# A change to a kernel

A Trainium2 kernel in raw Bass. Each change is traced through the code before it is run; then its result is given, and at the end why.

## The inputs

From the reference program:

~~~python
kernel_name = 'mk_adaln_ffn_d1_seqx_r2_c54201'
_drawn_inputs = setup_inputs
def setup_inputs(seed: int=0):
    np.random.seed(seed)
    _w = jnp.asarray
    def _rec_inputs():
        import jax
        import jax.numpy as jnp
        _rk = jax.random.key(seed)
        x = -0.000125 + 0.9999 * jax.random.normal(jax.random.fold_in(_rk, 1), (8, 512, 1024), jnp.float32)
        _lenS = 512 - jax.random.randint(jax.random.fold_in(_rk, 7), (8,), 0, max(1, 512 // 4) + 1, jnp.int32)
        _lenS2 = 512 - jax.random.randint(jax.random.fold_in(_rk, 8), (8,), 0, max(1, 512 // 4) + 1, jnp.int32)
        cond_2048 = 0.000782532 + 0.100527 * jax.random.normal(jax.random.fold_in(_rk, 11), (8, 1024), jnp.float32)
        return (x, cond_2048)
    x, cond_2048 = _rec_inputs()
    def _L0_cond_setup():
        import jax, jax.numpy as jnp
        import numpy as np
        key = jax.random.key(seed)
        k1, k2, k3 = jax.random.split(key, 3)
        B, L, D, K = (4, 2048, 1024, 4)
        x = jax.random.normal(k1, (B, L, D), dtype=jnp.float32)
        w = jax.random.normal(k2, (K, 1, D), dtype=jnp.float32) * 0.1
        b = jax.random.normal(k3, (D,), dtype=jnp.float32) * 0.1
        return {'x': x, 'w': w, 'b': b}
    _L0_cond_all = _L0_cond_setup()
    _L0_cond_in = {k: v for k, v in _L0_cond_all.items() if k in ('b',)}
    del _L0_cond_all
    def _L0_ffn_setup():
        import jax, jax.numpy as jnp
        import numpy as np
        B, S, H, E = (2, 2048, 1024, 8)
        key = jax.random.key(seed)
        k1, k2, k3 = jax.random.split(key, 3)
        x = jax.random.normal(k1, (B, S, H), dtype=jnp.float32)
        w_router = jax.random.normal(k2, (E, H), dtype=jnp.float32) * (1.0 / np.sqrt(H))
        w_experts = jax.random.normal(k3, (E, H, H), dtype=jnp.float32) * (1.0 / np.sqrt(H))
        return {'x': x, 'w_router': w_router, 'w_experts': w_experts}
    _L0_ffn_all = _L0_ffn_setup()
    _L0_ffn_in = {k: v for k, v in _L0_ffn_all.items() if k in ('w_router', 'w_experts')}
    del _L0_ffn_all
    return {'x': x, 'cond_2048': cond_2048, 'L0_cond_b': _L0_cond_in['b'], 'L0_ffn_w_router': _L0_ffn_in['w_router'], 'L0_ffn_w_experts': _L0_ffn_in['w_experts']}
def setup_inputs(seed=0):
    import zlib
    import numpy as np
    out = dict(_drawn_inputs(seed))
    spreads = {}
    factors = {}
    for name, (base, spread) in spreads.items():
        noise = np.random.default_rng([zlib.crc32(name.encode()), seed]).standard_normal(out[name].shape)
        drawn = base * np.exp(spread * noise) if base else spread * noise
        out[name] = jnp.asarray(drawn.astype(out[name].dtype))
    for name, factor in factors.items():
        out[name] = (out[name] * factor).astype(out[name].dtype)
    return out
~~~

## The kernel

This version passes the check below. Parts that the changes do not touch are left out, as marked.

~~~python
from contextlib import ExitStack
import numpy as np
import concourse.bass as bass
from concourse import mybir
ALU = mybir.AluOpType
ACT = mybir.ActivationFunctionType
AX = mybir.AxisListType
F32 = mybir.dt.float32
F32R = mybir.dt.float32r
BF16 = mybir.dt.bfloat16
I32 = mybir.dt.int32
U32 = mybir.dt.uint32
P = 128
BATCH, SEQ, H, TAPS, EXPERTS = 8, 512, 1024, 8, 8
TOKENS = BATCH * SEQ
HC = H // P
GROUP = 2
GROUPS = BATCH // GROUP
GT = GROUP * SEQ
TPG = GT // P
TILES = TOKENS // P
HALF = 512
QUARTER = H // 4
PIECE = QUARTER // HC
# ... lines 25 to 31 stand in the diff
SUB = P // (2 * CH)
STEPS = SEQ // PHASES
X_LEN = GROUP * (SEQ + PHASES)
X_PE_LEN = SUB * 2 * GROUP * STEPS
PE_UNITS = GROUPS * N_PE
DVE_UNITS = GROUPS * N_DVE
PE_RING = 3
DVE_RING = 4
# ... lines 40 to 48 stand in the diff
    return g * N_DVE + c - N_PE
def seeded_by_act(m):
    return m > 0 and m % 2 == 0
def tap_order():
    order, done, marks = [], {}, 0
    for pair in range(0, DVE_UNITS, 2):
        last = {m: done.get(m - PRE_RING) for m in (pair, pair + 1)}
        for k in (FIRST_TAP, *range(FIRST_TAP)):
            for m in (pair, pair + 1):
                if k == FIRST_TAP and seeded_by_act(m):
                    continue
                order.append((m, k, last[m]))
                marks += GROUP if k == LAST_TAP else 1
# ... lines 62 to 66 left out
PAIR = 2 * TAPS
NEXT = PAIR - 1
LAST = GROUPS - 1
FIRST = LAST * GT // EXPERTS // P
# ... lines 71 to 76 left out
ID_COPIES = 16
ROW = H + ID_COPIES
C_IDENT = 0
C_CHANNEL = P
C_PHASE = C_CHANNEL + CH
C_ONES = C_PHASE + PHASES
# ... lines 83 to 90 left out
C_BIAS = C_TAPS + N_DVE * TAPS
C_ROUTER = C_BIAS + N_DVE
C_BIAS_V = C_ROUTER
N_CONST = C_BIAS_V + N_PE * SUB
PAIRS = PHASES * EXPERTS
WINDOW = 2 * PAIRS - EXPERTS
def constants(conv_w, conv_b, router):
    c = np.zeros((P, N_CONST + 2 * P + N_DVE * WINDOW), np.float32)
    e, p = np.arange(EXPERTS), np.arange(P)
    c[:, C_IDENT:C_IDENT + P] = np.eye(P)
    c[:, C_CHANNEL:C_CHANNEL + CH] = p[:, None] % CH == np.arange(CH)
    c[:, C_PHASE:C_PHASE + PHASES] = p[:, None] // CH % PHASES == np.arange(PHASES)
# ... lines 103 to 107 left out
    c[:, C_SPLIT:C_SPLIT + TILES] = P * np.arange(TILES)
    c[:, C_SLOT:C_SLOT + SLOTS] = np.arange(SLOTS)
    tile = np.arange(TILES)
    c[:, C_TOKEN:C_TOKEN + TILES] = tile // TPG * GT + tile % TPG + PHASES * p[:, None]
    c[:, C_TAPS:C_BIAS] = conv_w[:, N_PE * P:].reshape(TAPS, N_DVE, P).transpose(2, 1, 0).reshape(P, -1)
    c[:, C_BIAS:C_ROUTER] = conv_b[N_PE * P:].reshape(N_DVE, P).transpose(1, 0)
    windows = c[:, N_CONST + 2 * P:].reshape(P, N_DVE, WINDOW)
    windows[:, :, PAIRS - EXPERTS:PAIRS] = router[:, N_PE * P:].reshape(EXPERTS, N_DVE, P).transpose(2, 1, 0)
    c[:, C_BIAS_V:N_CONST] = by_channel(conv_b).reshape(P, -1)
    c[:, N_CONST:N_CONST + P] = np.triu(np.ones((P, P)), 1)
    c[:, N_CONST + P:N_CONST + 2 * P] = 1.0
    return c
def lay_out_x(x):
    v = x.reshape(GROUPS, GROUP, SEQ, H)
    steps = v[..., :N_PE * P].reshape(GROUPS, GROUP, STEPS, PHASES, N_PE, SUB, 2, CH).transpose(0, 4, 3, 7, 5, 6, 1, 2)
    pe = np.zeros((GROUPS, N_PE, 2, PHASES, CH, SUB, 2, GROUP, STEPS), x.dtype)
    pe[:, :, 0, ..., 1:] = steps[..., :-1]
    pe[:, :, 1] = steps
    dve = np.zeros((GROUPS, N_DVE, P, GROUP, SEQ + PHASES), x.dtype)
    dve[..., PHASES:] = v[..., N_PE * P:].reshape(GROUPS, GROUP, SEQ, N_DVE, P).transpose(0, 3, 4, 1, 2)
    return pe.reshape(GROUPS, N_PE, P, X_PE_LEN), dve.reshape(GROUPS, N_DVE, P, X_LEN)
def lay_out_bands(w):
    out = np.zeros((2 * PHASES, CH, N_PE, SUB, 2, PHASES), w.dtype)
    v = w[:, :N_PE * P].reshape(TAPS, N_PE, SUB, 2, CH)
    for r in range(2 * PHASES):
        for j in range(PHASES):
            k = r - PHASES - j + TAPS - 1
# ... lines 135 to 149 stand in the diff
            return ctx.enter_context(nc.sbuf_tensor(name, shape, dt))
        def over(name, shape, at, dt=F32):
            return nc.alloc_sbuf_tensor_at(name, shape, dt, offset=at)
        def sem(name):
            return ctx.enter_context(nc.semaphore(name))
        y_sorted = nc.dram_tensor("y_sorted", [ROWS, ROW], F32, kind="Internal").ap()
        KB = 1024
        w_at = -(-nc.sbuf_base // 32) * 32
        w_sb = sb("w_sb", [P, 2 * HC * H], F32R)
        slot_at = w_at + 64 * KB
        ys = sb("ys", [P, 2, RING, HC, P], F32R)
        y_blk = sb("y_blk", [P, RING, 4, HC, PIECE])
        x_row = sb("x_row", [P, RING, H])
        sb("row_ends0", [P, TPG * ID_COPIES])
        raw_at = slot_at + 4 * TPG * ROW
        w_raw = sb("w_raw", [P, HC, H])
        sb("row_ends1", [P, TPG * ID_COPIES])
        x_at = raw_at + 4 * TPG * ROW
        x_all = sb("x_all", [P, PE_RING + DVE_RING, X_LEN])
        y_pre = sb("y_pre", [P, PRE_RING, GT])
        y_all = sb("y_all", [P, HC, GT])
# ... lines 171 to 190 stand in the diff
        empty_row = stage[1][:, TPG - 1, :]
        cst = sb("cst", [P, N_CONST])
        warm = sb("warm", [P, 2])
        before = sb("before", [P, 2 * P], BF16)
        token = sb("token", [P, TILES], I32)
        top = sb("top", [P, TPG])
        pick = sb("pick", [P, TPG, EXPERTS])
        chosen = sb("chosen", [P, TPG, EXPERTS], BF16)
        place = sb("place", [P, TPG + 1, EXPERTS])
        pos = sb("pos", [P, TPG])
        pos_i = sb("pos_i", [P, GROUPS, TPG], I32)
        per = sb("per", [P, 12, EXPERTS])
# ... lines 203 to 213 left out
        def const(at, n=EXPERTS):
            return cst[:, at:at + n]
        taps = const(C_TAPS, N_DVE * TAPS).rearrange("p (c k) -> p c k", c=N_DVE)
        bias = const(C_BIAS, N_DVE)
        bias_v = const(C_BIAS_V, N_PE * SUB).rearrange("p (c s) -> p c s", c=N_PE)
        def x_pe(n):
            return x_wide[n % PE_RING][:, :].rearrange("p (s a n) -> p s a n", s=SUB, a=2)
        def x_dve(m):
            return x_all[:, PE_RING + m % DVE_RING, :].rearrange("p (b t) -> p b t", b=GROUP)
        def y_tile(c, q):
            return y_all[:, c, q * P:(q + 1) * P]
        def rows_of(g):
            return stage[g % 2]
        ps = ctx.enter_context(nc.psum_tensor("ps", [P, 8, HALF], F32))
        out_ps = [ps[:, 2 * k:2 * k + 2, :].rearrange("p a n -> p (a n)") for k in range(RING)]
        turn_ps = [ps[:, 5 + h, :] for h in range(TURN_RING)]
        part_ps = ps[:, 4, 0:P]
        logit_ps = ps[:, 4, P:P + PAIRS]
        rank_ps = ps[:, 4, P + PAIRS:P + PAIRS + (TPG + 1) * EXPERTS].rearrange("p (t e) -> p t e", t=TPG + 1)
# ... lines 233 to 239 stand in the diff
        warm_zero = sem("warm_zero")
        bands_ready = sem("bands_ready")
        bands_act = sem("bands_act")
        router_ready = sem("router_ready")
        before_ready = sem("before_ready")
        token_ready = sem("token_ready")
        no_token_ready = sem("no_token_ready")
        x_in = [sem(f"x_in{s}") for s in range(PE_RING + DVE_RING)]
        conv_mm = sem("conv_mm")
        seeded = sem("seeded")
        conv_out = sem("conv_out")
        taps_done = sem("taps_done")
        logit_done = sem("logit_done")
# ... lines 253 to 262 left out
        ids_written = sem("ids_written")
# ... lines 264 to 286 left out
            for q in range(4):
                queue.dma_start(y_blk[32 * q:32 * q + 32, k, :, :, :].rearrange("p t m f -> p t (m f)"),
                                src[:, q]).then_inc(y_got[k], 16)
        block = ctx.enter_context(nc.Block(no_gpsimd_drain=True))
        @block.sync
        def _(sp):
            def load_pe(n):
                if n >= PE_RING:
                    sp.wait_ge(conv_mm, n - PE_RING + 1)
                sp.dma_start(x_wide[n % PE_RING][:, :], x_p[n // N_PE, n % N_PE]).then_inc(x_in[n % PE_RING], 16)
            def load_dve(m):
                if m >= DVE_RING:
# ... lines 299 to 307 stand in the diff
            def load_first(n):
                row = sp.value_load(lead_i[0:1, n:n + 1], min_val=0, max_val=ROWS - P)
                load_y(sp, row, n)
            def load_raw(e, c):
                src = experts[bass.ds(e, 1), :, c, :].rearrange("e p f -> (e p) f")
                sp.dma_start(w_raw[:, c, :], src).then_inc(raw_in[c], 16)
            sp.dma_start(band_v[:, :, :, :, :], conv_v).then_inc(band_in, 16)
            load_pe(0)
            load_dve(0)
            load_pe(1)
# ... lines 318 to 325 stand in the diff
            sp.dma_start(count_f[:, :], consts[:, N_CONST:N_CONST + 2 * P]).then_inc(count_in, 16)
            sp.dma_start(router_p[:, :, :].rearrange("p c n -> p (c n)"), consts[:, N_CONST + 2 * P:]).then_inc(windows_in, 16)
# ... lines 328 to 334 stand in the diff
            sp.wait_ge(first_known, 1)
            e = sp.value_load(one_i[0:1, 0:1], min_val=0, max_val=EXPERTS - 1)
            sp.wait_ge(taps_done, TAPS_DONE[DVE_UNITS - 2])
            load_lead(e, LEAD_ORDER[0])
            sp.wait_ge(y_out[0], 2 * TPG * 16)
            sp.wait_ge(y_out[1], TPG * 16)
            load_first(0)
            sp.wait_ge(taps_done, TAPS_DONE[DVE_UNITS - 1])
            for c in LEAD_ORDER[1:4]:
                load_lead(e, c)
            load_first(1)
            sp.wait_ge(conv_mm, PE_UNITS)
            for c in LEAD_ORDER[4:]:
                load_lead(e, c)
            sp.wait_ge(y_got[FIRST % RING], (FIRST // RING + 1) * 64)
            sp.wait_ge(y_got[(FIRST + 1) % RING], ((FIRST + 1) // RING + 1) * 64)
            sp.wait_ge(y_out[1], 2 * TPG * 16)
            sp.wait_ge(table_ready, 1)
            loads = sp.value_load(one_i[0:1, 1:2], min_val=0, max_val=EXPERTS - 1)
            with sp.Fori(0, EXPERTS - 1) as n:
                with sp.If(n < loads):
                    e = sp.value_load(load_i[0:1, bass.ds(n, 1)], min_val=0, max_val=EXPERTS - 1)
                    for c in range(HC):
                        sp.wait_ge(w_split, n * HC + (c + 1))
                        load_raw(e, c)
        @block.scalar
        def _(act):
            act.dma_start(cst[:, :], consts[:, 0:N_CONST]).then_inc(const_in, 16)
# ... lines 363 to 365 left out
            def spread_router(j):
                return nc.scalar.activation(router_d[:, :, :, j * EXPERTS:(j + 1) * EXPERTS].rearrange("p c s e -> p (c s) e"),
                                            router_w[:, :, :, :].rearrange("p c s e -> p (c s) e"), ACT.Identity,
                                            scale=const(C_PHASE + j, 1))
            def copy_conv(g, c):
                n = g * N_PE + c
                if g:
                    act.wait_ge(logit_done, nth_turn(g - 1, c) + 1)
                act.wait_ge(conv_mm, n + 1)
                for q in range(SUB):
                    cp = nc.scalar.activation(y_tile(c, q), conv_ps(n, q), ACT.Identity,
                                              bias=bias_v[:, c, q:q + 1])
                cp.then_inc(conv_out, 1)
            def seed(m):
                act.wait_ge(x_in[PE_RING + m % DVE_RING], (m // DVE_RING + 1) * 16)
                if m >= PRE_RING:
                    act.wait_ge(taps_done, TAPS_DONE[m - PRE_RING])
                c = m % N_DVE
                nc.scalar.activation(y_pre[:, m % PRE_RING, :].rearrange("p (b t) -> p b t", b=GROUP), x_dve(m)[:, :, PHASES:],
                                     ACT.Identity, bias=bias[:, c:c + 1], scale=taps[:, c, FIRST_TAP:FIRST_TAP + 1]
                                     ).then_inc(seeded, 1)
            def copy_rows(g, c):
                n = nth_turn(g, c)
                if g == 1 and n == g * HC:
                    act.wait_ge(before_ready, 1)
                    act.wait_ge(no_token_out, EXPERTS * 16)
                if g == 2 and n == g * HC:
                    act.wait_ge(y_out[0], TPG * 16)
                if g == LAST and n == g * HC:
                    act.wait_ge(y_out[1], TPG * 16)
                for h in range(2):
                    act.wait_ge(turned, n * 2 + h + 1)
                    tp = turn_ps[(n * 2 + h) % TURN_RING]
                    if c < N_PE:
                        to = rows_of(g)[:, :, c * P + h * (P // 2):c * P + (h + 1) * (P // 2)].rearrange("p j (q i) -> p q j i", i=CH)
                        cp = nc.scalar.copy(to, tp.rearrange("p (q j i) -> p q j i", q=SUB, j=PHASES))
                    else:
                        cp = nc.scalar.copy(rows_of(g)[:, 4 * h:4 * h + 4, c * P:(c + 1) * P],
                                            tp.rearrange("p (j n) -> p j n", j=TPG // 2))
                    cp.then_inc(turn_copied, 1)
            def copy_parts(g):
                if g:
                    act.wait_ge(logits_ready, g)
                act.wait_ge(logit_done, (g + 1) * HC)
                nc.scalar.copy(parts[:, :], part_ps).then_inc(part_copied, 1)
            def high(n, c):
# ... lines 412 to 418 stand in the diff
            def lead_row(t):
                return act.value_load(lead_i[0:1, t:t + 1], min_val=0, max_val=ROWS - P)
            def slot_row(t):
                return act.value_load(tab_i[0:1, 0, bass.ds(t, 1)], min_val=0, max_val=ROWS - P)
            def high_y(t, k):
                act.wait_ge(y_blocks, t + 1)
                nc.scalar.copy(ys[:, HI, k, :, :].rearrange("p c s -> p (c s)"),
                               y_cols[k][:, :, :].rearrange("p c s -> p (c s)")).then_inc(ys_hi, 1)
            def high_w(t):
                new = act.value_load(tab_i[0:1, 2, bass.ds(t, 1)], min_val=0, max_val=1)
                with act.If(new == 1):
                    nth = act.value_load(tab_i[0:1, 1, bass.ds(t, 1)], min_val=1, max_val=EXPERTS - 1)
                    for c in range(HC):
                        act.wait_ge(gemm_chunk, (t - 1) * HC + (c + 1))
                        high(nth, c)
            def spread_taps(c, i):
                return nc.scalar.activation(bands[:, c, :, :, :].rearrange("p s a (j i) -> p (s a j) i", i=CH)[:, :, i],
# ... lines 436 to 444 stand in the diff
                sp_ = spread_router(j)
            sp_.then_inc(router_ready, 1)
            copy_conv(0, 1)
            for g in range(LAST):
                copy_conv(g, 2)
                if g == 0:
                    seed(2)
                    copy_rows(g, 0)
# ... lines 453 to 491 stand in the diff
            for c in LEAD_ORDER[2:6]:
                high_lead(c)
            load_y(act, lead_row(2), 0)
            for c in LEAD_ORDER[6:]:
                high_lead(c)
            high_y(1, 1)
            high_y(2, 0)
            act.wait_ge(first_table, 1)
            act.wait_ge(y_out[1], 2 * TPG * 16)
            load_y(act, slot_row(FIRST), FIRST % RING)
            load_y(act, slot_row(FIRST + 1), (FIRST + 1) % RING)
            high_y(FIRST, FIRST % RING)
# ... lines 504 to 517 left out
        @block.vector
        def _(dve):
            V = nc.vector
            V.memset(warm[:, :], 0.0).then_inc(warm_zero, 1)
            V.memset(warm_rows[:, :], 0.0).then_inc(warm_zero, 1)
            dve.wait_ge(band_in, 16)
            dve.wait_ge(const_in, 16)
            def spread_taps(c, a, b):
                n = 2 * (b - a)
                V.tensor_tensor(bands[:, c, a:b, :, :].rearrange("p s a (j i) -> p (s a) j i", i=CH),
                                band_v[:, c, a:b, :, :].rearrange("p s a j -> p (s a) j").unsqueeze(3).to_broadcast(
                                    [P, n, PHASES, CH]),
                                const(C_CHANNEL, CH).unsqueeze(1).unsqueeze(1).to_broadcast([P, n, PHASES, CH]),
# ... lines 531 to 537 stand in the diff
                    c = m % N_DVE
                    y = y_pre[:, m % PRE_RING, :].rearrange("p (b t) -> p b t", b=GROUP)
                    tap = taps[:, c, k:k + 1]
                    if last is not None:
                        dve.wait_ge(taps_done, last)
                    if k == 0 and seeded_by_act(m):
                        dve.wait_ge(seeded, m // 2)
                    if k == FIRST_TAP:
                        dve.wait_ge(x_in[PE_RING + m % DVE_RING], (m // DVE_RING + 1) * 16)
                        V.tensor_scalar(y, x_dve(m)[:, :, PHASES:], tap, bias[:, c:c + 1], ALU.mult, ALU.add).then_inc(taps_done, 1)
                        continue
                    if k < LAST_TAP:
                        V.scalar_tensor_tensor(out=y, in0=x_dve(m)[:, :, k + 1:k + 1 + SEQ], scalar=tap, in1=y, op0=ALU.mult,
                                               op1=ALU.add).then_inc(taps_done, 1)
                        continue
                    if m >= N_DVE:
                        dve.wait_ge(logit_done, nth_turn(m // N_DVE - 1, N_PE + c) + 1)
                    for b in range(GROUP):
                        by_phase = y_all[:, N_PE + c, :].rearrange("p (j b t) -> p b t j", j=PHASES, b=GROUP)[:, b]
                        V.scalar_tensor_tensor(out=by_phase,
                                               in0=x_dve(m)[:, b, k + 1:k + 1 + SEQ].rearrange("p (t j) -> p t j", j=PHASES),
                                               scalar=tap, in1=y[:, b, :].rearrange("p (t j) -> p t j", j=PHASES),
                                               op0=ALU.mult, op1=ALU.add).then_inc(taps_done, 1)
                at[0] += n
# ... lines 562 to 566 left out
            def choose(g):
                logits = logit_ps.rearrange("p (t e) -> p t e", t=TPG)
                def per_token(a):
                    return a.unsqueeze(2).to_broadcast([P, TPG, EXPERTS])
                def per_tile(a):
                    return a.unsqueeze(1).to_broadcast([P, TPG, EXPERTS])
                dve.wait_ge(logits_ready, g + 1)
                step(V.tensor_reduce(top[:, :], logits, AX.X, ALU.max))
                step(V.tensor_tensor(pick[:, :, :], logits, per_token(top[:, :]), ALU.is_equal))
                step(V.tensor_tensor(pick[:, :, :], pick[:, :, :], per_tile(const(C_FIRST)), ALU.mult))
                step(V.tensor_reduce(top[:, :], pick[:, :, :], AX.X, ALU.max))
                step(V.tensor_scalar(top[:, :], top[:, :], 1.0, None, ALU.max))
                V.tensor_tensor(chosen[:, :, :], per_token(top[:, :]), per_tile(const(C_FIRST)), ALU.is_equal
                                ).then_inc(chosen_ready, 1)
            base = per[:, 0, :]
            def place_rows(g):
                dve.wait_ge(ranked, g + 1)
                dve.wait_ge(chosen_ready, g + 1)
                start = const(C_BASE) if g == 0 else base
                step(V.tensor_tensor(place[:, :, :], rank_ps, start.unsqueeze(1).to_broadcast([P, TPG + 1, EXPERTS]), ALU.add))
                step(V.tensor_tensor(pick[:, :, :], place[:, 0:TPG, :], chosen[:, :, :], ALU.mult))
                step(V.tensor_reduce(pos[:, :], pick[:, :, :], AX.X, ALU.add))
                V.tensor_copy(pos_i[:, g, :], pos[:, :]).then_inc(pos_ready, 1)
                step(V.tensor_copy(base, place[:, TPG, :]))
# ... lines 591 to 679 left out
                                y_cols[k][:, :, :].rearrange("p c s -> p (c s)"),
                                ys[:, HI, k, :, :].rearrange("p c s -> p (c s)").bitcast(F32), ALU.subtract).then_inc(ys_lo, 1)
            def residual(t, k, nth_of_ring):
                dve.wait_ge(gemm_chunk, (t + 1) * HC)
                dve.wait_ge(x_got[k], nth_of_ring * 16)
                V.tensor_tensor(x_row[:, k, :], out_ps[k], x_row[:, k, :], ALU.add).then_inc(res_done, 1)
            def residual_third():
                dve.wait_ge(gemm_chunk, 3 * HC)
                dve.wait_ge(third_got, 16)
                V.tensor_tensor(x_third[:, :], out_ps[0], x_third[:, :], ALU.add).then_inc(res_done, 1)
            def low_w(t):
                new = dve.value_load(tab_i[0:1, 2, bass.ds(t, 1)], min_val=0, max_val=1)
                with dve.If(new == 1):
# ... lines 693 to 716 stand in the diff
            low_lead(0, LEAD_ORDER[0])
            dve.wait_ge(logit_done, nth_turn(LAST, N_PE - 1) + 1)
            low_lead(1, LEAD_ORDER[1])
            low_y(0, 0)
            low_lead(2, LEAD_ORDER[2])
            turn_blocks(1, 1, 1)
            low_lead(3, LEAD_ORDER[3])
            choose(LAST)
            low_lead(4, LEAD_ORDER[4])
            place_rows(LAST)
            for n in range(5, HC):
                low_lead(n, LEAD_ORDER[n])
            low_y(1, 1)
# ... lines 730 to 749 left out
                        t = i * RING + (LOOP + k)
                        o = (LOOP + k + 1) % RING
                        turn_blocks(t + 1, o, i + ((LOOP + k + 1) // RING + 1))
                        residual(t - 1, o, i + 2)
                        low_y(t + 1, o)
                        low_w(t + 1)
            with dve.If(last < full):
                residual(last * RING + (LOOP + 1), (LOOP + 1) % RING, last + 3)
        @block.tensor
        def _(pe):
            def conv(g, c, between=None):
                n = g * N_PE + c
# ... lines 762 to 773 stand in the diff
                for q in range(SUB):
                    if n == 0 and q == SUB // 2:
                        pe.wait_ge(bands_ready, 2)
                    if between and q == SUB // 2:
                        between(g - 1)
                    for a in range(2):
                        mm = nc.tensor.matmul(conv_ps(n, q)[a * (P // 2):(a + 1) * (P // 2), :], bands[:, c, q, a, :],
                                              x_pe(n)[:, q, a, :], start=True, stop=True, skip_group_check=True)
                mm.then_inc(conv_mm, 1)
            def wait_chunk(g, c):
                if c < N_PE:
                    pe.wait_ge(conv_out, g * N_PE + c + 1)
                else:
                    pe.wait_ge(taps_done, TAPS_DONE[dve_unit(g, c)])
            def logit(c, q):
                h = q % 2
                if c < N_PE:
                    weights = router_d[:, c, q, :]
                else:
                    weights = router_p[:, c - N_PE, PAIRS - EXPERTS - q * EXPERTS:2 * PAIRS - EXPERTS - q * EXPERTS]
                return nc.tensor.matmul(part_ps[h * PAIRS:(h + 1) * PAIRS, :], weights, y_tile(c, q),
                                        start=(c == TURN_ORDER[0] and q < 2), stop=(c == TURN_ORDER[-1] and q >= SUB - 2),
                                        skip_group_check=True)
            def turn_and_logits(g, c):
                n = nth_turn(g, c)
                wait_chunk(g, c)
                for h in range(2):
                    half = n * 2 + h
                    if half >= TURN_RING:
                        pe.wait_ge(turn_copied, half - TURN_RING + 1)
                    for q in range(4):
                        tr = nc.tensor.transpose(turn_ps[half % TURN_RING][:, q * P:(q + 1) * P], y_tile(c, 4 * h + q), ident)
                    tr.then_inc(turned, 1)
                if g and n == g * HC:
                    pe.wait_ge(pos_ready, g)
                if g == 0 and c == N_PE:
                    pe.wait_ge(windows_in, 16)
                for q in range(SUB):
                    mm = logit(c, q)
                mm.then_inc(logit_done, 1)
            def finish_logits(g):
                pe.wait_ge(part_copied, g + 1)
                nc.tensor.matmul(logit_ps, parts[:, :], ident[:, 0:PAIRS], start=True, stop=False, skip_group_check=True)
                nc.tensor.matmul(logit_ps, parts[:, :], ident[:, PAIRS:], start=False, stop=True, skip_group_check=True
                                 ).then_inc(logits_ready, 1)
            def rank(g):
# ... lines 820 to 822 left out
                                 skip_group_check=True)
                for t in range(TPG):
                    mm = nc.tensor.matmul(rank_ps[:, t + 1:, :], before[:, P:],
                                          chosen[:, t, :].unsqueeze(1).to_broadcast([P, TPG - t, EXPERTS]),
                                          start=False, stop=(t == TPG - 1), skip_group_check=True)
                mm.then_inc(ranked, 1)
            pe.wait_ge(warm_zero, 2)
            for _ in range(WARM_MM):
                nc.tensor.matmul(turn_ps[0], warm_rows[:, 0:P], warm_rows[:, :], start=True, stop=True)
            pe.wait_ge(const_in, 16)
            conv(0, 0)
            conv(0, 1)
# ... lines 835 to 844 stand in the diff
                    turn_and_logits(g, 0)
# ... lines 846 to 871 stand in the diff
                if not (isinstance(t, int) and t < RING):
                    pe.wait_ge(res_done, t - 1)
                chunks = LEAD_ORDER if nth is None else range(HC)
                for n, c in enumerate(chunks):
                    if nth is None:
                        pe.wait_ge(w_split, n + 1)
                    elif c % 2 == 0 and nth is not True:
                        pe.wait_ge(w_split, nth * HC + (c + 2))
                    for a, b in ((HI, HI), (HI, LO), (LO, HI)):
                        for f in range(2):
                            mm = nc.tensor.matmul(out_ps[k][:, f * HALF:(f + 1) * HALF], ys[:, a, k, c, :],
                                                  w_sb[:, (b * HC + c) * H + f * HALF:(b * HC + c) * H + (f + 1) * HALF],
# ... lines 884 to 886 left out
                    if nth is None and n == 0:
                        finish_logits(LAST)
                    if nth is None and n == 2:
                        rank(LAST)
# ... lines 891 to 907 left out
        def _(pool):
# ... lines 909 to 919 left out
            def at(ap):
                return bass.IndirectOffsetOnAxis(ap=ap.bitcast(U32), axis=0)
            def scatter_y(g):
# ... lines 923 to 926 left out
                for j in range(TPG):
                    G.indirect_dma_start(y_sorted, at(pos_i[:, g, j:j + 1]), rows_of(g)[:, j, :], None, bounds_check=last_row,
                                         oob_is_err=False).then_inc(y_out[g % 2], 16)
            def write_ids(g):
                if g == 0:
                    pool.wait_ge(token_ready, 1)
                elif g == 1:
# ... lines 934 to 937 left out
                ids = token[:, g * TPG:(g + 1) * TPG].unsqueeze(2).to_broadcast([P, TPG, ID_COPIES])
# ... lines 939 to 945 left out
            def gather_x(k, index):
                pool.sem_inc(dma_allowed, 1)
                G.indirect_dma_start(x_row[:, k, :], None, x_rows, at(index), bounds_check=last_token,
                                     oob_is_err=False).then_inc(x_got[k], 16)
            def scatter(t, k, index):
                pool.wait_ge(res_done, t + 1)
                pool.sem_inc(dma_allowed, 1)
                G.indirect_dma_start(out, at(index), x_row[:, k, :], None, bounds_check=last_token,
                                     oob_is_err=False).then_inc(row_out[k], 16)
            def gather_third():
                pool.wait_ge(taps_done, TAPS_DONE[DVE_UNITS - 1])
                pool.sem_inc(dma_allowed, 1)
                G.indirect_dma_start(x_third[:, :], None, x_rows, at(ids_first[:, 2, 0:1]), bounds_check=last_token,
                                     oob_is_err=False).then_inc(third_got, 16)
            def scatter_third():
                pool.wait_ge(res_done, 3)
                pool.sem_inc(dma_allowed, 1)
                G.indirect_dma_start(out, at(ids_first[:, 2, 0:1]), x_third[:, :], None, bounds_check=last_token,
# ... lines 964 to 995 left out
            scatter_y(LAST)
# ... lines 997 to 1028 left out
            pool.wait_ge(x_got[(LOOP + 1) % RING], (last + 3) * 16)
            pool.wait_ge(third_out, 16)
            pool.wait_ge(row_out[LOOP % RING], (last + 2) * 16)
            pool.wait_ge(row_out[(LOOP + 1) % RING], (full + 2) * 16)
def kernel(x, cond_2048, L0_cond_b, L0_ffn_w_router, L0_ffn_w_experts):
    import numpy as _np
    import concourse.bacc as _bacc
    from concourse import mybir as _mybir
    from concourse.bass_utils import run_bass_kernel_spmd as _run
    x = _np.asarray(x)
    conv_w, conv_b = _np.asarray(cond_2048), _np.asarray(L0_cond_b)
    router = _np.asarray(L0_ffn_w_router)
    arrays = {
# ... lines 1042 to 1049 stand in the diff
    }
    arrays = {k: _np.ascontiguousarray(v) for k, v in arrays.items()}
    nc = _bacc.Bacc("TRN2", target_bir_lowering=False, num_devices=1)
    args = [nc.dram_tensor(k, v.shape, _mybir.dt.from_np(v.dtype), kind="ExternalInput").ap() for k, v in arrays.items()]
    out = nc.dram_tensor("out", (TOKENS, H), _mybir.dt.float32, kind="ExternalOutput").ap()
    build(nc, *args, out)
    r = _run(nc, [arrays], core_ids=[0])
    return r.results[0]["out"].reshape(BATCH, SEQ, H)
~~~

## The check

Each version is built for the chip and then run in the instruction-level simulator with its race detector on. The run must end, and the outputs must be finite and agree with the reference within bounds. A version can fail by a data race, a semaphore race, a deadlock, NaN or inf, wrong values, a read of memory that it has not written, or a refusal by the build. The simulator fills memory that was never written with NaN and refuses most reads of bytes that still belong to an earlier tile.

## Change 1, to the kernel above

~~~diff
--- before.py
+++ after.py
@@ -25,7 +25,7 @@
 NO_TOKEN = 2 * TOKENS
 ROWS = EXPERTS * TOKENS
 HI, LO = 0, 1
-N_PE = 5
+N_PE = 6
 N_DVE = HC - N_PE
 PHASES = TAPS
 CH = P // (2 * PHASES)
@@ -40,9 +40,9 @@
 PRE_RING = 3
 TURN_RING = 3
 WARM_MM = 11
-BUILT = 3
-TURN_ORDER = (0, 1, 2, 5, 3, 4, 6, 7)
+TURN_ORDER = (0, 1, 2, 3, 6, 4, 5, 7)
 LEAD_ORDER = (4, 5, 6, 7, 0, 1, 2, 3)
+BANDS_BY_DVE, BANDS_BY_ACT = (0, 2, 3, 5), (1, 4)
 def nth_turn(g, c):
     return g * HC + TURN_ORDER.index(c)
 def dve_unit(g, c):
@@ -135,15 +135,10 @@
             if 0 <= k < TAPS:
                 out[r, :, :, :, :, j] = v[k].transpose(3, 0, 1, 2)
     return out.reshape(P, N_PE, SUB, 2, PHASES)
-def spread_bands(v):
-    out = np.zeros((v.shape[1], P, SUB, 2, PHASES, CH), v.dtype)
-    for p in range(P):
-        out[:, p, :, :, :, p % CH] = v[p]
-    return out
 def by_channel(v):
     a = v[..., :N_PE * P].reshape(-1, N_PE, SUB, 2, CH)
     return np.broadcast_to(a.transpose(3, 4, 1, 2, 0)[:, None], (2, PHASES, CH, N_PE, SUB, a.shape[0])).reshape(P, N_PE, SUB, a.shape[0])
-def build(nc, x_p, x_t, x_rows, conv_v, conv_full, router_v, experts, consts, out):
+def build(nc, x_p, x_t, x_rows, conv_v, router_v, experts, consts, out):
     ctx = ExitStack()
     with ctx:
         def sb(name, shape, dt=F32):
@@ -171,20 +166,20 @@
         pre_at = x_at + 4 * (PE_RING + DVE_RING) * X_LEN
         assert nc.sbuf_base == pre_at + 4 * (PRE_RING + HC) * GT
         assert x_at + 32 * KB <= pre_at + 4 * GT
-        bands = over("bands", [P, N_PE, SUB, 2, P // 2], w_at + 14 * KB)
-        x_wide = [over(f"x_wide{n}", [P, X_PE_LEN], at) for n, at in enumerate((w_at + 34 * KB, w_at + 42 * KB, x_at))]
+        bands = over("bands", [P, N_PE, SUB, 2, P // 2], w_at + 12 * KB)
+        x_wide = [over(f"x_wide{n}", [P, X_PE_LEN], at) for n, at in enumerate((w_at + 36 * KB, w_at + 44 * KB, x_at))]
         assert 4 * X_PE_LEN <= 4 * PE_RING * X_LEN
-        router_d = over("router_d", [P, N_PE, SUB, PHASES * EXPERTS], w_at + 54 * KB)
-        parts = over("parts", [P, P], w_at + 12 * KB)
-        router_p = over("router_p", [P, N_DVE, WINDOW], w_at + 12 * KB + 4 * P)
+        router_d = over("router_d", [P, N_PE, SUB, PHASES * EXPERTS], w_at + 52 * KB)
+        parts = over("parts", [P, P], w_at + 10 * KB)
+        router_p = over("router_p", [P, N_DVE, WINDOW], w_at + 10 * KB + 4 * P)
         assert 4 * (P + N_DVE * WINDOW) <= 2 * KB
         y_cols = [over(f"y_cols{k}", [P, HC, P], slot_at + 8 * KB + 4 * KB * k) for k in range(RING)]
         stage = [over("rows_even", [P, TPG, ROW], slot_at), over("rows_odd", [P, TPG, ROW], raw_at)]
         w_lead = over("w_lead", [P, HC, H], x_at)
         count_f = over("count_f", [P, 2 * P], raw_at)
         warm_rows = over("warm_rows", [P, HALF], slot_at, BF16)
-        band_v = over("band_v", [P, BUILT, SUB, 2, PHASES], raw_at + 2 * KB)
-        router_w = over("router_w", [P, N_PE, SUB, EXPERTS], raw_at + 5 * KB)
+        band_v = over("band_v", [P, N_PE, SUB, 2, PHASES], raw_at + 4 * (ROW + ID_COPIES))
+        router_w = over("router_w", [P, N_PE, SUB, EXPERTS], raw_at + KB)
         cmp = over("cmp", [P, 3, SLOTS - EARLY, EXPERTS], pre_at + 4 * GT)
         x_third = over("x_third", [P, H], pre_at + 2 * 4 * GT)
         assert 3 * (SLOTS - EARLY) * EXPERTS <= GT
@@ -233,7 +228,6 @@
         def conv_ps(n, q):
             return ps[:, n % 2 * 2 + q // 4, q % 4 * P:(q % 4 + 1) * P]
         band_in = sem("band_in")
-        band_full = [sem(f"band_full{c}") for c in range(BUILT, N_PE)]
         router_in = sem("router_in")
         const_in = sem("const_in")
         count_in = sem("count_in")
@@ -299,9 +293,6 @@
                     sp.wait_ge(taps_done, TAPS_DONE[m - DVE_RING])
                 s = PE_RING + m % DVE_RING
                 sp.dma_start(x_all[:, s, :], x_t[m // N_DVE, m % N_DVE]).then_inc(x_in[s], 16)
-            def load_bands(c):
-                sp.dma_start(bands[:, c, :, :, :].rearrange("p s a n -> p (s a n)"), conv_full[c - BUILT]
-                             .rearrange("p s a j i -> p (s a j i)")).then_inc(band_full[c - BUILT], 16)
             def load_lead(e, c):
                 src = experts[bass.ds(e, 1), :, c, :].rearrange("e p f -> (e p) f")
                 sp.dma_start(w_lead[:, c, :], src).then_inc(raw_in[c], 16)
@@ -318,8 +309,6 @@
             load_dve(1)
             sp.dma_start(router_w[:, :, :, :], router_v).then_inc(router_in, 16)
             load_pe(2)
-            load_bands(3)
-            load_bands(4)
             load_pe(3)
             load_dve(2)
             load_dve(3)
@@ -328,7 +317,7 @@
             m = DVE_RING
             for n in range(PE_RING + 1, PE_UNITS):
                 load_pe(n)
-                if n in (6, 8, 11, 14):
+                if n in (8, 12):
                     load_dve(m)
                     load_dve(m + 1)
                     m += 2
@@ -412,7 +401,7 @@
                 act.wait_ge(raw_in[c], (n + 1) * 16)
                 nc.scalar.copy(w_sb[:, c * H:(c + 1) * H], w_raw[:, c, :]).then_inc(w_hi, 1)
             def high_lead(c):
-                if c == 3:
+                if c == 2:
                     act.wait_ge(logits_ready, GROUPS)
                 act.wait_ge(raw_in[c], 16)
                 nc.scalar.copy(w_sb[:, c * H:(c + 1) * H], w_lead[:, c, :]).then_inc(w_hi, 1)
@@ -436,9 +425,10 @@
                                             band_v[:, c, :, :, :].rearrange("p s a j -> p (s a j)"), ACT.Identity,
                                             scale=const(C_CHANNEL + i, 1))
             act.wait_ge(band_in, 16)
-            for i in range(CH):
-                sp_ = spread_taps(1, i)
-            sp_.then_inc(bands_act, 1)
+            for c in BANDS_BY_ACT:
+                for i in range(CH):
+                    sp_ = spread_taps(c, i)
+                sp_.then_inc(bands_act, 1)
             copy_conv(0, 0)
             act.wait_ge(router_in, 16)
             for j in range(PHASES):
@@ -453,39 +443,42 @@
                     copy_conv(g, 3)
                     copy_rows(g, 1)
                     copy_conv(g, 4)
+                    copy_rows(g, 2)
+                    copy_conv(g, 5)
                 else:
                     copy_conv(g, 3)
+                    copy_conv(g, 4)
                     copy_rows(g, 0)
-                    copy_conv(g, 4)
-                    seed(4 * g + 2)
+                    copy_conv(g, 5)
                     copy_rows(g, 1)
-                copy_rows(g, 2)
-                copy_rows(g, 5)
+                    copy_rows(g, 2)
                 copy_rows(g, 3)
-                if g + 1 < LAST:
-                    seed(4 * g + 4)
+                if g < 2:
+                    seed(2 * g + 4)
+                copy_rows(g, 6)
                 copy_rows(g, 4)
                 if g + 1 < LAST:
                     copy_conv(g + 1, 0)
-                copy_rows(g, 6)
+                copy_rows(g, 5)
                 copy_rows(g, 7)
                 copy_parts(g)
                 if g + 1 < LAST:
                     copy_conv(g + 1, 1)
             copy_conv(LAST, 0)
             copy_conv(LAST, 1)
+            copy_conv(LAST, 2)
             copy_rows(LAST, 0)
-            copy_conv(LAST, 2)
+            copy_conv(LAST, 3)
             copy_rows(LAST, 1)
+            copy_conv(LAST, 4)
             copy_rows(LAST, 2)
-            copy_conv(LAST, 3)
-            copy_rows(LAST, 5)
-            copy_conv(LAST, 4)
+            copy_conv(LAST, 5)
             copy_rows(LAST, 3)
+            copy_rows(LAST, 6)
             high_lead(LEAD_ORDER[0])
             copy_rows(LAST, 4)
             high_lead(LEAD_ORDER[1])
-            copy_rows(LAST, 6)
+            copy_rows(LAST, 5)
             high_y(0, 0)
             copy_rows(LAST, 7)
             copy_parts(LAST)
@@ -531,7 +524,8 @@
                                 ALU.mult).then_inc(bands_ready, 1)
             spread_taps(0, 0, SUB // 2)
             spread_taps(0, SUB // 2, SUB)
-            spread_taps(2, 0, SUB)
+            for c in BANDS_BY_DVE[1:]:
+                spread_taps(c, 0, SUB)
             at = [0]
             def add_taps(n):
                 for m, k, last in TAP_ORDER[at[0]:at[0] + n]:
@@ -693,24 +687,21 @@
                     nth_load = dve.value_load(tab_i[0:1, 1, bass.ds(t, 1)], min_val=1, max_val=EXPERTS - 1)
                     for c in range(HC):
                         low(nth_load, c)
-            add_taps(PAIR + NEXT)
-            add_taps(5)
+            add_taps(PAIR)
+            add_taps(9)
             choose(0)
-            add_taps(3)
+            add_taps(1)
             place_rows(0)
-            add_taps(NEXT - 8)
+            add_taps(NEXT - 10)
+            add_taps(13)
+            choose(1)
+            add_taps(1)
+            place_rows(1)
+            add_taps(NEXT - 14)
             add_taps(NEXT)
-            add_taps(3)
-            choose(1)
-            add_taps(3)
-            place_rows(1)
-            add_taps(NEXT - 6)
-            add_taps(6)
             choose(2)
-            add_taps(2)
             place_rows(2)
             find_lead()
-            add_taps(NEXT - 8)
             assert at[0] == len(TAP_ORDER)
             turn_blocks(0, 0, 1)
             dve.wait_ge(conv_mm, PE_UNITS)
@@ -762,12 +753,10 @@
                 if g == 0:
                     if c == 0:
                         pe.wait_ge(bands_ready, 1)
-                    elif c < BUILT and c % 2:
-                        pe.wait_ge(bands_act, c // 2 + 1)
-                    elif c < BUILT:
-                        pe.wait_ge(bands_ready, 3)
+                    elif c in BANDS_BY_ACT:
+                        pe.wait_ge(bands_act, BANDS_BY_ACT.index(c) + 1)
                     else:
-                        pe.wait_ge(band_full[c - BUILT], 16)
+                        pe.wait_ge(bands_ready, BANDS_BY_DVE.index(c) + 2)
                 pe.wait_ge(x_in[n % PE_RING], (n // PE_RING + 1) * 16)
                 if n >= 2:
                     pe.wait_ge(conv_out, n - 1)
@@ -835,10 +824,12 @@
             for g in range(LAST):
                 if g:
                     conv(g, 2, finish_logits)
-                    conv(g, 3, rank)
-                    conv(g, 4)
+                    conv(g, 3)
+                    conv(g, 4, rank)
+                    conv(g, 5)
                     turn_and_logits(g, 0)
                     turn_and_logits(g, 1)
+                    turn_and_logits(g, 2)
                 else:
                     conv(g, 2)
                     pe.wait_ge(router_ready, 1)
@@ -846,26 +837,27 @@
                     conv(g, 3)
                     turn_and_logits(g, 1)
                     conv(g, 4)
-                turn_and_logits(g, 2)
-                turn_and_logits(g, 5)
+                    turn_and_logits(g, 2)
+                    conv(g, 5)
                 turn_and_logits(g, 3)
+                turn_and_logits(g, 6)
                 if g + 1 < LAST:
                     conv(g + 1, 0)
                 turn_and_logits(g, 4)
-                turn_and_logits(g, 6)
+                turn_and_logits(g, 5)
                 if g + 1 < LAST:
                     conv(g + 1, 1)
                 turn_and_logits(g, 7)
             conv(LAST, 0, finish_logits)
-            conv(LAST, 1, rank)
+            conv(LAST, 1)
+            conv(LAST, 2, rank)
             turn_and_logits(LAST, 0)
-            conv(LAST, 2)
+            conv(LAST, 3)
             turn_and_logits(LAST, 1)
-            conv(LAST, 3)
+            conv(LAST, 4)
             turn_and_logits(LAST, 2)
-            turn_and_logits(LAST, 5)
-            conv(LAST, 4)
-            for c in TURN_ORDER[4:]:
+            conv(LAST, 5)
+            for c in TURN_ORDER[3:]:
                 turn_and_logits(LAST, c)
             def gemm(t, k, nth):
                 pe.wait_ge(ys_lo, t + 1)
@@ -1042,8 +1034,7 @@
         "x_p": lay_out_x(x)[0],
         "x_t": lay_out_x(x)[1],
         "x_rows": x.reshape(TOKENS, H),
-        "conv_v": lay_out_bands(conv_w)[:, :BUILT],
-        "conv_full": spread_bands(lay_out_bands(conv_w)[:, BUILT:]),
+        "conv_v": lay_out_bands(conv_w),
         "router_v": by_channel(router),
         "experts": _np.asarray(L0_ffn_w_experts).reshape(EXPERTS, H, 4, HC, PIECE).transpose(0, 2, 4, 3, 1).reshape(EXPERTS, P, HC, H),
         "consts": constants(conv_w, conv_b, router),
~~~

### Trace

1. The diff in order.
   - `N_PE` becomes 6, so `N_DVE`=2, `PE_UNITS`=24, `DVE_UNITS`=8.
   - `TURN_ORDER` changes, `BUILT` goes, and `BANDS_BY_*` appear.
   - `spread_bands` and the `conv_full` argument go.
   - `bands`, `x_wide`, `router_d`, `parts`, `router_p`, `band_v` and `router_w` move.
   - Semaphores `band_full` and the `load_bands` DMAs go.
   - `load_dve` now follows n = 8 and 12. The guard in `high_lead` moves to c==2.
   - ACT spreads chunks 1 and 4. ACT order, seeds, DVE taps and PE order are rewritten.
   - The host arrays drop `conv_full`.

2. Space inside `w_sb` (64 KB).
   - `bands` is 6·8·2·64·4 = 24 KB at 12..36. `x_wide` takes 36..44 and 44..52.
   - `router_d` is 6·8·64·4 = 12 KB at 52..64, ending exactly at the limit.
   - `parts` plus `router_p` are 512+2·120·4 = 1472 bytes from 10 KB, so the 2 KB assert holds and nothing overlaps.

3. Staging at `raw_at`.
   - `count_f` is 0..1024. `router_w` is 6·8·8·4 = 1536 bytes, 1024..2560. `band_v` starts at 4·1056 = 4224 and takes 3072 bytes, to 7296.
   - Could `write_ids(1)` hit them? Id columns of row j are 4160j+4096 to 4160j+4160: 4096..4160 and 8256..8320. Both miss. `empty_row` starts at 29120.
   - `copy_rows(1,0)` is the first copy to overwrite part of the area. It needs `turned` from PE code past conv(0,5), which waited for every band, and past `router_ready`. Those reads are therefore over.

4. Band counts.
   - DVE raises `bands_ready` for 0a, 0b, 2, 3, 5, giving 1..5. PE waits 1 and 2 for c=0, then `index(c) + 2` = 3, 4, 5.
   - ACT raises `bands_act` to 1 (c=1) and 2 (c=4). PE waits 1 and 2. Every chunk has a writer and an exact count.

5. Tap count. Units 2, 4, 6 are seeded, so pairs have 16, 15, 15, 15 entries, 61 in all. The calls give 16+9+1+5+13+1+1+15 = 61, and the assertion closes. ACT runs `seed(2)`, `seed(4)` (g=0), `seed(6)` (g=1), meeting `seeded` 1, 2, 3. `seed(4)` reuses y_pre slot 1 after `TAPS_DONE[1]`; `seed(6)` reuses slot 0 after `TAPS_DONE[3]`.

6. Loads. After n=8, units 4 and 5; after n=12, units 6 and 7. m ends at 8, so all are loaded. Does `load_dve(7)`, which waits `TAPS_DONE[3]`, hold back a load that unit 3 needs?
   - Unit 3 follows `place_rows(0)`, which needs rank(0) in conv(1,4), n=10. `load_pe(10)` is already issued.
   - Its last tap waits logit_done nth_turn(0,7)+1 = 8, from group 0. No cycle.
   - `seed(4)` needs `load_dve(4)`, behind `load_pe(8)`, which waits conv_mm 6. conv(0,5) comes before turn 3 on PE, so that is met before ACT reaches the seed.
   - `seed(6)` needs units 2 and 3 done. Neither depends on later ACT work.

7. `conv_out` chain.
   - ACT copies run n = 0,1,2,…,23 in order: (g+1,0) and (g+1,1) are inside the loop for g=0,1, and (3,0),(3,1) follow it.
   - conv n waits `conv_out` n−1, so its bank pair n%2 has been emptied by copy n−2.
   - First trip: conv(0,5) needs 4, from copy_conv(0,3), before `copy_rows(0,1)`.
   - Middle: conv(1,5), n=11, needs 10, from copy_conv(1,3), before `copy_rows(1,0)`. Conv(1,4) with rank needs 9 and choose(0), whose 25 taps need only seed(2).
   - Last: conv(3,5) needs 22, from copy_conv(3,3), after rows 0. Turn 0 precedes it on PE. No cycle.

8. Turning order. ACT and PE both go 0,1,2,3,6,4,5,7 in every group; LAST runs 0,1,2 then `TURN_ORDER[3:]`. In group 1, half 19 waits `turn_copied` 17, from `copy_rows(1,0)`; ACT reaches that after copy_conv(1,4), already computed. The ring holds.

9. Bank 4. `finish_logits(g-1)` and `rank(g-1)` both precede `turn_and_logits(g,0)`, whose logits wait `pos_ready` g. DVE has read rank by then. For LAST they sit in conv(3,0) and conv(3,2). `choose(2)` follows all taps: the last tap of unit 7 waits logit_done 24, reached after turn(2,7), which needs only `TAPS_DONE[5]`. No wait points back at choose(2).

10. y_all reuse. Units 2..7 wait logit_done 5, 8, 13, 16, 21, 24, matching positions 4 and 7. copy_conv(1,5) waits 7, its position 6 plus one.

11. Weight area reuse.
   - `high_lead(4)` writes 16..20 KB over `bands`, after copy_conv(3,5) waited conv_mm 24.
   - HI chunk 2 is 8..12 KB, containing `parts` and `router_p`; c==2 waits `logits_ready` 4. Chunks 0 and 1 are 0..8 KB, free. Chunk 3 comes after 2.
   - Could that wait hang? `finish_logits(LAST)` runs after the first gemm chunk, which needs `ys_lo` 1 and `w_split` 1; ACT has already done high_y(0,0) and lead 4. It closes.
   - LO chunk 4 is 48..52, old `x_wide[1]`, after conv_mm 24. LO 5..7 are `router_d`, after logit_done nth_turn(3,5)+1 = 31, and chunk 5 is the last PE chunk turned. LO 0 is 32..36, the tail of `bands`, covered.

12. `w_lead` over x.
   - Chunk 4, 16384..20480, meets DVE slots 0 and 1 (units 4, 5), finished before unit 6.
   - Chunks 5..7 reach slots 2, 3 and y_pre slot 0, after `TAPS_DONE[7]`.
   - Chunks 0..3 reach `x_wide[2]`, after conv_mm 24.

13. Operands and host. The DVE spread for c=3 and 5 has the shape [P,16,8,8] used for c=2. `lay_out_bands` gives (128,6,8,2,8), matching `band_v`. The `build` arguments match the seven arrays. `windows_in` is waited at c=6, the first DVE chunk turned. Pool and table lines left out cannot be traced; the visible ones use symbolic counts or literals that do not depend on `N_PE`.

14. No open fault remains. The riskiest access is HI chunk 2 over `parts`/`router_p`, closed by `if c == 2: act.wait_ge(logits_ready, GROUPS)`; next is SP blocking on `TAPS_DONE[3]` after n=12, closed by rank(0) sitting at n=10. The forecast is a pass.

Verdict before the run: it passes the check (chance of passing: 87 in 100).

### Result

The version passed the check. It also gave the right result on a Trainium2 chip.

## Why change 1 passed

A near version failed with a data race:

~~~text
RaceCondition: Single-core race (core 0)
WRITE(rows_odd_59) without proper synchronization with prior op READ(band_v_63) which is Activation instruction #18, but this WRITE is only synchronized with Activation instructions through #10.
Prior Instruction I-369 : ACT Activation out=[dt.float32@bands_49_set+4103:[[6144, 128], [8, 128]]] in=[dt.float32@band_v_63_set+512:[[768, 128], [1, 128]], 0, dt.float32@cst_set+135:[[357, 128], [1, 1]], 0] func=ActivationFunctionType.Identity  update:S[bands_act]++1
Current Instruction I-3638 :  PL TensorCopy out=[dt.int32@rows_odd_59_set+1024:[[8320, 128], [1040, 8], [1, 16]]] in=[dt.int32@token_set+8:[[32, 128], [1, 8], [0, 16]]]  update:S[ids_written]++1
~~~

From that version to this one:

~~~diff
--- before.py
+++ after.py
@@ -179,6 +179,6 @@
         count_f = over("count_f", [P, 2 * P], raw_at)
         warm_rows = over("warm_rows", [P, HALF], slot_at, BF16)
-        band_v = over("band_v", [P, N_PE, SUB, 2, PHASES], raw_at + 2 * KB)
-        router_w = over("router_w", [P, N_PE, SUB, EXPERTS], raw_at + 5 * KB)
+        band_v = over("band_v", [P, N_PE, SUB, 2, PHASES], raw_at + 4 * (ROW + ID_COPIES))
+        router_w = over("router_w", [P, N_PE, SUB, EXPERTS], raw_at + KB)
         cmp = over("cmp", [P, 3, SLOTS - EARLY, EXPERTS], pre_at + 4 * GT)
         x_third = over("x_third", [P, H], pre_at + 2 * 4 * GT)
~~~

`band_v` and `router_w` are overlays on `rows_odd`, where Pool's id copy for group 1 lands. A row is 1040 floats, so its id columns are bytes 4160j+4096 to 4160j+4160. The message shows that copy: `rows_odd_59_set+1024` with `[1040, 8], [1, 16]`.

In this version `band_v` starts at `raw_at + 4 * (ROW + ID_COPIES)`, byte 4224, and its 3072 bytes end at 7296. It lies between id columns 4096..4160 and 8256..8320. `router_w` at `raw_at + KB` ends at 2560.

The near version kept `raw_at + 2 * KB`. With six chunks `band_v` filled 2048..5120. The named read, `band_v_63_set+512`, starts chunk 4 at byte 4096, on row 0's id columns. It is the last chunk 4 spread on ACT, #18, while the Pool write was ordered only through #10. The waits of `write_ids(1)` are left out, but the message states this gap.

The rule comes from the message: a write must be ordered after an earlier read of the same bytes. The new placement removes the shared bytes and adds no wait. In the passing kernel `BUILT` = 3 protected the old offset: `band_v` held 1536 bytes, 2048..3584.

The trace in hindsight. The forecast was right. Step 3 decided it, computing both id ranges and finding that they "miss"; that is the near version's fault exactly, though step 14 ranks other accesses as riskier.

Step 6 is false in "Unit 3 follows place_rows(0)": the pair of units 2 and 3 has 15 entries, and 9+1 = 10 stand before `place_rows(0)`; only the last five follow.

Step 12 is false in "Chunks 0..3 reach `x_wide[2]`": that buffer is 8192 bytes, so only chunks 0 and 1 do. Chunk 3, 12288..16384, meets DVE slot 0 from 12480; unit 4 there is finished by then.

Step 13 left the Pool and table lines untraced; the result settles that doubt for this check and the chip run.

To carry over. When a change enlarges a staging buffer laid over another, recompute its byte range against every strided write into the underlying buffer, including small column writes by an engine whose waits do not cover the staging reads.
